# A change to a kernel

A Trainium2 kernel in raw Bass for eight cores. Each change is traced through the code before it is run; then its result is given, and at the end why.

## The inputs

From the reference program:

~~~python
kernel_name = 'mk_prb_d1_jaxref_1024_c22093'
def setup_inputs(seed: int = 0):
    np.random.seed(seed)
    _w = jnp.asarray
    def _L0_attn_setup():
        import jax, jax.numpy as jnp
        import numpy as np
        BSZ, T, DM, N = (8, 4096, 1024, 64)
        LN_EPS = 1e-05
        key = jax.random.key(seed)
        ks = jax.random.split(key, 7)
        return {'x': jax.random.normal(ks[0], (BSZ, T, DM), jnp.float32), 'log_A': jax.random.normal(ks[1], (DM, N), jnp.float32) * 0.01 - 4.0, 'B_param': jax.random.normal(ks[2], (DM, N), jnp.float32) * 0.01, 'C_param': jax.random.normal(ks[3], (DM, N), jnp.float32) * 0.01, 'D_param': jnp.ones((DM,), jnp.float32), 'log_dt': jax.random.normal(ks[4], (DM,), jnp.float32) * 0.01 - 4.0, 'ln_gamma': jnp.ones((DM,), jnp.float32), 'ln_beta': jnp.zeros((DM,), jnp.float32), 'W_out': jax.random.normal(ks[5], (DM, DM), jnp.float32) / np.sqrt(DM).astype(np.float32), 'b_out': jnp.zeros((DM,), jnp.float32)}
    _L0_attn_in = _L0_attn_setup()
    def _L0_ffn_setup():
        import jax, jax.numpy as jnp
        import numpy as np
        EMB = 1024
        FF = 4 * EMB
        def _ternary(w):
            scale = jnp.maximum(jnp.mean(jnp.abs(w)), 1e-08)
            w_t = jnp.clip(jnp.round(w / scale), -1.0, 1.0)
            return w + jax.lax.stop_gradient(w_t - w)
        key = jax.random.key(seed)
        kx, k1, k2, kb1, kb2 = jax.random.split(key, 5)
        x = jax.random.normal(kx, (4, 2048, EMB), dtype=jnp.float32)
        lim1 = 1.0 / np.sqrt(EMB)
        lim2 = 1.0 / np.sqrt(FF)
        W1 = jax.random.uniform(k1, (FF, EMB), jnp.float32, -lim1, lim1)
        b1 = jax.random.uniform(kb1, (FF,), jnp.float32, -lim1, lim1)
        W2 = jax.random.uniform(k2, (EMB, FF), jnp.float32, -lim2, lim2)
        b2 = jax.random.uniform(kb2, (EMB,), jnp.float32, -lim2, lim2)
        return {'x': x, 'W1': W1, 'b1': b1, 'W2': W2, 'b2': b2}
    _L0_ffn_in = _L0_ffn_setup()
    _d = {
        "L0_attn_x": _L0_attn_in["x"],
        "L0_attn_log_A": _L0_attn_in["log_A"],
        "L0_attn_B_param": _L0_attn_in["B_param"],
        "L0_attn_C_param": _L0_attn_in["C_param"],
        "L0_attn_D_param": _L0_attn_in["D_param"],
        "L0_attn_log_dt": _L0_attn_in["log_dt"],
        "L0_attn_ln_gamma": _L0_attn_in["ln_gamma"],
        "L0_attn_ln_beta": _L0_attn_in["ln_beta"],
        "L0_attn_W_out": _L0_attn_in["W_out"],
        "L0_attn_b_out": _L0_attn_in["b_out"],
        "L0_ffn_W1": _L0_ffn_in["W1"],
        "L0_ffn_b1": _L0_ffn_in["b1"],
        "L0_ffn_W2": _L0_ffn_in["W2"],
        "L0_ffn_b2": _L0_ffn_in["b2"],
    }
    _x0 = _d["L0_attn_x"]
    _d["L0_attn_x"] = jax.random.normal(jax.random.fold_in(jax.random.key(seed), 1), (8, 2048, 1024), dtype=_x0.dtype)
    del _x0
    return _d
~~~

## The kernel

This version passes the check below. Parts that the changes do not touch are left out, as marked.

~~~python
import math
import numpy as np
from contextlib import ExitStack
import concourse.bass as bass
import concourse.mybir as mybir
from concourse.bass_utils import run_bass_kernel_spmd
F32 = mybir.dt.float32
BF16 = mybir.dt.bfloat16
FP8 = mybir.dt.float8e4
U8 = mybir.dt.uint8
U32 = mybir.dt.uint32
AF = mybir.ActivationFunctionType
ALU = mybir.AluOpType
AX = mybir.AxisListType
T, D, NS, L, M, FF = 2048, 1024, 64, 128, 16, 4096
NU = 4
KX = 5
NKX = KX + 1
PAIRS = [(k, j) for k in range(NKX) for j in range(k + 1)]
NR = len(PAIRS)
NV = NR + NKX + 1
RW = 64
LAM0 = math.exp(-8.0)
TSn = 2048.0
EPS = 1e-5
NB, BT, NF, NP = 4, 512, 32, 16
ONE8, MINUS8 = 56.0, 184.0
NRES = 7
W1_ORDER = [7, 8, 9, 0, 10, 11, 1, 12, 13, 2, 14, 3, 4, 15, 5, 6]
W1_RANK = {p: i for i, p in enumerate(W1_ORDER)}
STREAM_SLOT = {7: 2, 8: 1, 9: 0, 10: 2, 11: 1, 12: 0, 13: 1, 14: 0, 15: 0}
STREAM_PREV = {10: 7, 11: 8, 12: 9, 13: 11, 14: 12, 15: 14}
STREAM_USE = {p: sum(1 for q in STREAM_SLOT if q < p and STREAM_SLOT[q] == STREAM_SLOT[p])
              for p in STREAM_SLOT}
NMR = 2 * NKX
CW = NU * 32 + (NKX - NU) * 64
RWID = 3 * 512 + 2 * 128
K_ORDER = [NU] + list(range(NU))
BC_ORDER = [NU] + list(range(NU))
NK = NU + 1
GROUPS = [[c] for c in range(4)] + [[c, c + 1] for c in range(4, M, 2)]
GROUP_OF = {c: g for g, cs in enumerate(GROUPS) for c in cs}
CUTS = [slice(0, 512), slice(512, 1024)]
LAST_CUTS = [slice(0, 512), slice(512, 768), slice(768, 1024)]
W2_ORDER = list(range(3, NP)) + [0, 1, 2]
def _bf16_pairs(a):
    bits = (np.ascontiguousarray(a, dtype=np.float32).view(np.uint32) >> 16).astype(np.uint16)
    return np.ascontiguousarray(bits).view(np.float32)
# ... lines 49 to 84 left out
def build_nc():
    nc = bass.Bass("TRN2", target_bir_lowering=False)
    def din(name, shape):
        return nc.dram_tensor(name, shape, F32, kind="ExternalInput")
# ... lines 89 to 104 left out
    out_t = nc.dram_tensor("out", [T, D], F32, kind="ExternalOutput")
    scr_yw = nc.dram_tensor("scr_yw", [T, D], F32)
    scr_t = nc.dram_tensor("scr_t", [128, 1], F32)
    cur = [16512]
    def place(size):
        at = cur[0]
        cur[0] = at + (size + 31) // 32 * 32
        assert cur[0] <= 229344, cur[0]
        return at
    def at(name, cols, dt, offset):
        return nc.alloc_sbuf_tensor_at(name, [128, cols], dt, offset=offset)
# ... lines 116 to 149 left out
    Va = [at(f"Va{i}", 8 * RW, BF16, a_H1 + 28672 + 1024 * i) for i in range(2)]
    S = at("S", 8 * NR, F32, a_H1 + 30720)
# ... lines 152 to 155 left out
    PF = at("PF", (NU + 1) * 128, F32, a_H2 + 28672)
    wv = [at("wv0", M * 128, BF16, a_H2 + 24576), at("wv1", M * 128, BF16, a_R)]
    PP = [at(f"PP{i}", (NU + 1) * 128, BF16, a_R + 4096 + 1280 * i) for i in range(2)]
# ... lines 159 to 184 left out
    cID = cIDf[:, :].bitcast(BF16)
    def small(name, cols, dt=F32):
        return at(name, cols, dt, place(cols * (2 if dt == BF16 else 4)))
    cst = small("cst", 4)
    bns = small("bns", M * 12)
    mv = small("mv", 2 * M)
    sd = small("sd", M)
    rstd = small("rstd", M)
    vt1 = small("vt1", M)
    y2 = small("y2", M)
    sd2 = small("sd2", M)
    rstd2 = small("rstd2", M)
    sa = small("sa", M)
    sb = small("sb", M)
    par = small("pars", NF + 24)
    b1s = par[:, 0:NF]
    gam8, bet8, D8 = (par[:, NF + 8 * i:NF + 8 * i + 8] for i in range(3))
    ab1 = small("ab1", NP)
    ab2 = small("ab2", NP)
    tot = small("tot", 4)
    thr = small("thr", 8)
    onesf = small("onesf", 128)
    dump = small("dump", 2)
# ... lines 208 to 210 left out
    pX = nc.alloc_psum_tensor("pX", [128, 1024], F32)
    pQ = nc.alloc_psum_tensor("pQ", [128, 1024], F32)
    pY = nc.alloc_psum_tensor("pY", [128, 1024], F32)
    pW = nc.alloc_psum_tensor("pW", [128, 1024], F32)
# ... lines 215 to 222 left out
    def sem(name):
        return st.enter_context(nc.semaphore(name))
    def out_psum(e, n, cs):
        return ptile[0][:, 0:256] if n == 2 else ptile[e % 4][:, cs]
    def bc_row(t, off, n=128, width=D):
        return bass.AP(t, off, [[0, n], [1, width]])
    with st:
# ... lines 230 to 266 left out
        s_gm = sem("s_gm")
        s_mrow = sem("s_mrow")
        s_mev = sem("s_mev")
        s_mom = sem("s_mom")
        s_var = sem("s_var")
        s_sq1 = sem("s_sq1")
        s_rs = sem("s_rs")
        s_rs2 = sem("s_rs2")
        s_PP = sem("s_PP")
        s_sq2 = sem("s_sq2")
        s_xn = sem("s_xn")
        s_T = sem("s_T")
        s_xTev = sem("s_xTev")
# ... lines 280 to 300 left out
        with nc.Block() as blk:
            @blk.sync
            def _(sy):
# ... lines 304 to 306 left out
                sy.wait_ge(d_abc, 16)
                def load_x(c):
                    sy.dma_start(gx[c][:, :],
                                 x_in.ap()[c * 128:(c + 1) * 128, :]).then_inc(d_x[c], 16)
                def load_wo(q):
                    sy.dma_start(wos[q][:, :], wo_in.ap()[q, :, :]).then_inc(d_wo[q], 16)
                def load_w1_sum(p):
# ... lines 314 to 325 left out
                    else:
# ... lines 327 to 331 left out
                        sy.dma_start(rw[sl][:, :], src).then_inc(d_rw[sl], 16)
                load_x(0)
                sy.dma_start(PF[:, :], cP_in.ap()).then_inc(d_PF, 16)
                sy.dma_start(cQ[:, :], cQ_in.ap()).then_inc(d_tab, 16)
                load_x(1)
                load_wo(0)
                load_wo(1)
                load_wo(2)
                load_x(2)
                load_wo(3)
                load_x(3)
                for n in range(NP):
                    load_w1_sum(W1_ORDER[n])
# ... lines 345 to 360 left out
                def load_w2_sum(i):
                    if i < 4:
                        sy.wait_ge(s_q1, 3 + i + 1)
                    else:
                        sy.wait_ge(s_ab2, i - 3)
                    sy.dma_start(kr[i % 4][:, :],
                                 w2_in.ap()[W2_ORDER[i], :, :]).then_inc(d_kr[i % 4], 16)
# ... lines 368 to 392 left out
                def load_xy(e):
                    sl = slice(e * 128, (e + 1) * 128)
                    if e >= 2:
                        sy.wait_ge(s_ep, e - 1)
                    else:
                        sy.wait_ge(s_q2, NP)
                    sy.dma_start(xr[e % 2][:, :], x_in.ap()[sl, :]).then_inc(d_xr[e % 2], 16)
                    sy.dma_start(yr[e % 2][:, :], scr_yw.ap()[sl, :]).then_inc(d_yr[e % 2], 16)
# ... lines 401 to 408 left out
                for i, cs in enumerate(LAST_CUTS):
                    sy.wait_ge(s_ep, M + i)
                    sy.dma_start(out_t.ap()[(M - 1) * 128:M * 128, cs],
                                 osb[1][:, cs]).then_inc(d_out[1], 16)
                sy.wait_ge(d_out[0], 16 * 8)
                sy.wait_ge(d_out[1], 16 * (7 + len(LAST_CUTS)))
            @blk.gpsimd
            def _(gp):
                gp.memset(Va[0][:, :], 0.0)
                gp.memset(Va[1][:, :], 0.0).then_inc(s_zero, 1)
                gp.memset(wv[0][:, :], 0.0)
                gp.memset(wv[1][:, :], 0.0).then_inc(s_zero, 1)
                gp.wait_ge(s_zero, 2)
                gp.dma_start(wv[0][0:NV, :], cWE_in.ap()).then_inc(d_we, 16)
                gp.dma_start(wv[1][RW:RW + NV, :], cWE_in.ap()).then_inc(d_we, 16)
                def load_x(c):
                    gp.wait_ge(s_xn, c - 3)
                    gp.dma_start(gx[c % 4][:, :],
                                 x_in.ap()[c * 128:(c + 1) * 128, :]).then_inc(d_xl[c % 4], 16)
                def store_yw(i):
                    gp.wait_ge(s_yWev, i + 1)
                    gp.dma_start(scr_yw.ap()[i * 128:(i + 1) * 128, :],
                                 yws[i % 2][:, :]).then_inc(d_yw[i % 2], 16)
                load_x(4)
                load_x(5)
                load_x(6)
                store_yw(0)
                load_x(7)
                store_yw(1)
                load_x(8)
                store_yw(2)
                load_x(9)
                load_x(10)
                store_yw(3)
                load_x(11)
                for i in range(4, M):
                    if i + 8 < M:
                        load_x(i + 8)
                    store_yw(i)
            @blk.scalar
            def _(ac):
                ac.wait_ge(s_cst, 1)
                ac.activation(dump[:, 0:1], cst[:, 0:1], AF.Exp)
                ac.dma_start(sel8f[0:2 * NU, :], cS_in.ap()).then_inc(d_sel, 16)
                ac.dma_start(gh[0:2 * NU, :], gh_in.ap()).then_inc(d_gh, 16)
# ... lines 454 to 457 left out
                ac.activation(dte[:, :], pY[:, 0:512], AF.Exp).then_inc(s_exp, 1)
                ac.wait_ge(d_lA, 16)
                ac.activation(lA[:, :], lA[:, :], AF.Exp).then_inc(s_exp, 1)
                ac.activation(dump[:, 1:2], cst[:, 0:1], AF.Sqrt, bias=cst[:, 2:3])
                mv3 = mv.ap().rearrange("p (c two) -> p c two", two=2)
                def gm_evict(i):
                    k = BC_ORDER[i]
                    ac.wait_ge(s_bc, i + 1)
                    ac.activation(gm[k][:, :], pB[i][:, :], AF.Copy, bias=0.0,
                                  scale=1.0).then_inc(s_gm, 1)
                def cast_wo(q):
                    ac.wait_ge(d_wo[q], 16)
                    ac.activation(woT[:, q * 2048:(q + 1) * 2048], wos[q][:, :], AF.Copy, bias=0.0,
                                  scale=1.0).then_inc(s_woa, 1)
                def sqrt1(g):
                    cs = slice(GROUPS[g][0], GROUPS[g][-1] + 1)
                    ac.wait_ge(s_var, g + 1)
                    ac.activation(sd.ap().unsqueeze(2)[:, cs, :], mv3[:, cs, 1:2], AF.Sqrt,
                                  bias=cst[:, 2:3]).then_inc(s_sq1, 1)
                def sqrt2(g):
                    cs = slice(GROUPS[g][0], GROUPS[g][-1] + 1)
                    ac.wait_ge(s_rs, g + 1)
                    ac.activation(sd2[:, cs], y2[:, cs], AF.Sqrt,
                                  bias=cst[:, 2:3]).then_inc(s_sq2, 1)
                def normalise(c):
                    ac.wait_ge(s_rs, GROUP_OF[c] + 1)
                    if c >= 4:
                        ac.wait_ge(s_Q, c - 3)
                        ac.wait_ge(s_u, NK * (c - 3))
                    ac.activation(xn[c % 4][:, :], gx[c % 4][:, :], AF.Identity,
                                  bias=sb[:, c:c + 1],
                                  scale=rstd[:, c:c + 1]).then_inc(s_xn, 1)
                def scale_PP(c):
                    if c == 1:
                        ac.wait_ge(d_PF, 16)
                    ac.wait_ge(s_rs2, GROUP_OF[c] + 1)
                    if c >= 2:
                        ac.wait_ge(s_ssm, c - 1)
                    ac.activation(PP[c % 2][:, :], PF[:, :], AF.Copy, bias=0.0,
                                  scale=rstd2[:, c:c + 1]).then_inc(s_PP, 1)
                def xT_evict(c):
                    ac.wait_ge(s_T, c + 1)
                    if c == 8:
                        ac.wait_ge(s_ab1, W1_RANK[10] + 1)
                    if c == 12:
                        ac.wait_ge(s_ab1, W1_RANK[13] + 1)
                    ac.activation(xT[:, c * 1024:(c + 1) * 1024], xbank[c % 2],
                                  AF.Copy, bias=0.0, scale=1.0).then_inc(s_xTev, 1)
                def VT_evict(c):
                    ac.wait_ge(s_vtr, c + 1)
                    if c >= 2:
                        ac.wait_ge(s_ssm, c - 1)
                    ac.activation(VTs[c % 2][:, :], vbank[:, 0:512], AF.Copy,
                                  bias=0.0, scale=1.0).then_inc(s_vt, 1)
                def abs1(n):
                    p = W1_ORDER[n]
                    if p >= NRES:
                        sl = STREAM_SLOT[p]
                        ac.wait_ge(d_rw[sl], 16 * (STREAM_USE[p] + 1))
                        src = dst = rw[sl]
                    else:
                        if p < 3:
                            ac.wait_ge(d_res1[p], 16)
                            src = res1[p]
                        else:
                            ac.wait_ge(d_kr[p - 3], 16)
                            src = kr[p - 3]
                        ac.wait_ge(s_ab1, n)
                        dst = junk
                    ac.activation(dst[:, :], src[:, :], AF.Abs,
                                  accum_out=ab1[:, n:n + 1]).then_inc(s_ab1, 1)
                def yT_evict(i):
                    ac.wait_ge(s_ssm, i + 1)
                    if i >= 2:
                        ac.wait_ge(s_wout, i - 1)
                    ac.activation(yT[i % 2][:, :], pS[i][:, :], AF.Copy,
                                  bias=0.0, scale=1.0).then_inc(s_yTev, 1)
                def yW_evict(i):
                    ac.wait_ge(s_wout, i + 1)
                    if i >= 2:
                        ac.wait_ge(d_yw[i % 2], 16 * (i // 2))
                    ac.activation(yws[i % 2][:, :], pO[i][:, :], AF.Copy,
                                  bias=0.0, scale=1.0).then_inc(s_yWev, 1)
                gm_evict(0)
                sqrt1(0)
                gm_evict(1)
                gm_evict(2)
                sqrt2(0)
                gm_evict(3)
                gm_evict(4)
                ac.activation(mrow[0:32, :], pQ[0:32, 512:1024], AF.Copy, bias=0.0,
                              scale=1.0).then_inc(s_mev, 1)
                cast_wo(0)
                xT_evict(0)
                sqrt1(1)
                ac.wait_ge(s_mrow, 2)
                ac.activation(mrow[32:64, :], pQ[32:64, 0:512], AF.Copy, bias=0.0,
                              scale=1.0).then_inc(s_mev, 1)
                sqrt2(1)
                normalise(1)
                scale_PP(1)
                VT_evict(0)
                xT_evict(1)
                cast_wo(1)
                yT_evict(0)
                VT_evict(1)
                sqrt1(2)
                yT_evict(1)
                sqrt2(2)
                normalise(2)
                scale_PP(2)
                sqrt1(3)
                VT_evict(2)
                yW_evict(0)
                xT_evict(2)
                sqrt2(3)
                normalise(3)
                scale_PP(3)
                yW_evict(1)
                yT_evict(2)
                xT_evict(3)
                VT_evict(3)
                abs1(0)
                yT_evict(3)
                sqrt1(4)
                normalise(4)
                sqrt2(4)
                yW_evict(2)
                xT_evict(4)
                normalise(5)
                VT_evict(4)
                abs1(1)
                yT_evict(4)
                xT_evict(5)
                sqrt1(5)
                normalise(6)
                sqrt2(5)
                VT_evict(5)
                abs1(2)
                yW_evict(3)
                xT_evict(6)
                normalise(7)
                abs1(3)
                sqrt1(6)
                for c in range(5, M):
                    yT_evict(c)
                    if c + 2 < M:
                        xT_evict(c + 2)
                    if c + 1 < M:
                        VT_evict(c + 1)
                    if c + 3 < M:
                        normalise(c + 3)
                    if c % 2 == 1 and c + 3 < M:
                        sqrt2(GROUP_OF[c + 3])
                    if c < M - 1:
                        abs1(c - 1)
                    if c >= M - 2:
                        abs1(c)
                    if c % 2 == 0 and c + 4 < M:
                        sqrt1(GROUP_OF[c + 4])
                    yW_evict(c - 1)
                yW_evict(M - 1)
                def gelu(b, f):
                    n = b * NF + f
                    ac.wait_ge(s_mm1, n + 1)
                    ac.activation(h[b][:, f * BT:(f + 1) * BT], pA[n % 8], AF.Gelu,
                                  bias=b1s[:, f:f + 1]).then_inc(s_gelu, 1)
                def abs2(i):
                    ac.wait_ge(d_kr[i % 4], 16 * (i // 4 + 2))
                    if i < 13:
                        dst = kr[i % 4]
                    else:
                        ac.wait_ge(s_ab2, i)
                        dst = junk
                    ac.activation(dst[:, :], kr[i % 4][:, :], AF.Abs,
                                  accum_out=ab2[:, i:i + 1]).then_inc(s_ab2, 1)
# ... lines 634 to 641 left out
            def _(dv):
# ... lines 643 to 655 left out
                mv3 = mv.ap().rearrange("p (c two) -> p c two", two=2)
                def stats(c):
                    if c < 4:
                        dv.wait_ge(d_x[c], 16)
                    else:
                        dv.wait_ge(d_xl[c % 4], 16 * (c // 4))
                    dv.bn_stats(bns[:, c * 12:c * 12 + 6], gx[c % 4][:, 0:512])
                    dv.bn_stats(bns[:, c * 12 + 6:c * 12 + 12], gx[c % 4][:, 512:1024])
                def aggregate(g):
                    for c in GROUPS[g]:
                        inst = dv.bn_aggr(mv[:, 2 * c:2 * c + 2], bns[:, 12 * c:12 * c + 12])
                    inst.then_inc(s_var, 1)
                def stats_group(g):
                    for c in GROUPS[g]:
                        stats(c)
                    dv.drain()
                    aggregate(g)
                def finish1(g):
                    cs = slice(GROUPS[g][0], GROUPS[g][-1] + 1)
                    dv.wait_ge(s_sq1, g + 1)
                    dv.reciprocal(rstd[:, cs], sd[:, cs])
                    dv.drain()
                    dv.tensor_tensor(vt1.ap().unsqueeze(2)[:, cs, :], mv3[:, cs, 1:2],
                                     rstd.ap().unsqueeze(2)[:, cs, :], ALU.mult)
                    dv.scalar_tensor_tensor(sb.ap().unsqueeze(2)[:, cs, :], mv3[:, cs, 0:1], -1.0,
                                            rstd.ap().unsqueeze(2)[:, cs, :],
                                            ALU.mult, ALU.mult)
                    dv.drain()
                    dv.tensor_tensor(y2[:, cs], vt1[:, cs], rstd[:, cs],
                                     ALU.mult).then_inc(s_rs, 1)
                    dv.tensor_scalar(sa[:, cs], rstd[:, cs], 1.0, None, ALU.add)
                def finish2(g):
                    cs = slice(GROUPS[g][0], GROUPS[g][-1] + 1)
                    dv.wait_ge(s_sq2, g + 1)
                    dv.reciprocal(rstd2[:, cs], sd2[:, cs]).then_inc(s_rs2, 1)
                    dv.drain()
                def cast_wo(q):
                    dv.wait_ge(d_wo[q], 16)
                    dv.tensor_copy(woT[:, q * 2048:(q + 1) * 2048],
                                   wos[q][:, :]).then_inc(s_wod, 1)
                def power(k):
                    dv.tensor_tensor(wk[k][:, :], wk[k - 1][:, :], lG[:, :],
                                     ALU.mult).then_inc(s_w, 1)
                dv.wait_ge(d_rows, 16)
                dv.tensor_tensor(rD[0:2, :], rows[0:2, 512:1024], rows[0:2, 1024:1536],
                                 ALU.mult).then_inc(s_rD, 1)
                dv.wait_ge(s_exp, 1)
                dv.wait_ge(d_abc, 16)
                dv.tensor_tensor(lB, lB, dte[:, :], ALU.mult)
                dv.drain()
                dv.tensor_tensor(wk[0][:, :], lC, lB, ALU.mult).then_inc(s_w, 1)
                dv.wait_ge(s_exp, 2)
                dv.tensor_tensor(lA[:, :], lA[:, :], dte[:, :], ALU.mult)
# ... lines 709 to 718 left out
                dv.wait_ge(d_gh, 16)
                dv.tensor_tensor(mrg[0:2 * NU, :], pQ[0:2 * NU, 512:1024], gh[0:2 * NU, :],
                                 ALU.mult).then_inc(s_mrg, 1)
                dv.drain()
                aggregate(0)
                power(4)
                finish1(0)
                dv.drain()
                dv.tensor_scalar(xn[0][:, :], gx[0][:, :], rstd[:, 0:1], sb[:, 0:1],
                                 ALU.mult, ALU.add).then_inc(s_xn, 1)
                dv.drain()
                v3 = [Va[i].ap().rearrange("p (b r) -> p b r", r=RW) for i in range(2)]
                m3 = mst.ap().rearrange("p (b r) -> p b r", r=NR)
                S3 = S.ap().rearrange("p (b r) -> p b r", r=NR)
                q3 = pQ[:, 0:8 * NR].rearrange("p (b r) -> p b r", r=NR)
                def state_factors():
                    mom = pQ[:, 512:512 + 8 * NKX].rearrange("p (k b) -> p k b", b=8)
                    dv.wait_ge(s_mom, 1)
                    dv.wait_ge(d_par, 16)
                    dv.wait_ge(s_zero, 1)
                    for i in range(2):
                        dv.tensor_tensor(
                            v3[i][:, :, NR:NR + NKX],
                            mom.rearrange("p k b -> p b k"),
                            bet8.unsqueeze(2).to_broadcast([128, 8, NKX]), ALU.mult)
                        dv.tensor_tensor(v3[i][:, :, NR + NKX:NR + NKX + 1],
                                         D8.unsqueeze(2), bet8.unsqueeze(2), ALU.mult)
                    for k in range(NKX):
                        r0 = k * (k + 1) // 2
                        inst = dv.tensor_tensor(
                            m3[:, :, r0:r0 + k + 1],
                            mom[:, k, :].unsqueeze(2).to_broadcast([128, 8, k + 1]),
                            gam8.unsqueeze(2).to_broadcast([128, 8, k + 1]), ALU.mult)
                    inst.then_inc(s_vm, 1)
                def scale_tables(c):
                    if c == GROUPS[GROUP_OF[c]][0]:
                        finish2(GROUP_OF[c])
                    if c == 0:
                        dv.wait_ge(d_PF, 16)
                        dv.wait_ge(d_tab, 16)
                    if c == 0 or c >= 4:
                        dv.tensor_scalar(PP[c % 2][:, :], PF[:, :], rstd2[:, c:c + 1], None,
                                         ALU.mult)
                    dv.tensor_scalar(cQs[c % 2][:, :], cQ[:, c * NR:(c + 1) * NR],
                                     rstd2[:, c:c + 1], None, ALU.mult)
                def product(c, k):
                    return dv.tensor_tensor(u[c % 2][k][:, :], xn[c % 4][:, :], gm[k][:, :],
                                            ALU.mult)
                def make_u(c):
                    dv.wait_ge(s_xn, c + 1)
                    if c >= 2:
                        dv.wait_ge(s_ssm, c - 1)
                    scale_tables(c)
                    for k in K_ORDER:
                        product(c, k).then_inc(s_u, 1)
                def make_V(c):
                    dv.wait_ge(s_Q, c)
                    if c == 1:
                        dv.tensor_copy(S3[:, :, :], q3).then_inc(s_S, 1)
                    else:
                        dv.tensor_tensor(S3[:, :, :], S3[:, :, :], q3, ALU.add).then_inc(s_S, 1)
                    dv.drain()
                    if c >= 2:
                        dv.wait_ge(s_vtr, c - 1)
                    dv.tensor_tensor(v3[c % 2][:, :, 0:NR], S3[:, :, :], m3[:, :, :],
                                     ALU.mult).then_inc(s_vm, 1)
                dv.wait_ge(s_gm, 1)
                product(0, NU)
                scale_tables(0)
                dv.drain().then_inc(s_u, 1)
                for k in range(NU):
                    dv.wait_ge(s_gm, BC_ORDER.index(k) + 1)
                    product(0, k).then_inc(s_u, 1)
                power(5)
                stats_group(1)
                finish1(1)
                cast_wo(2)
                state_factors()
                make_u(1)
                make_V(1)
                cast_wo(3)
                stats_group(2)
                make_V(2)
                finish1(2)
                stats_group(3)
                make_u(2)
                finish1(3)
                make_V(3)
                make_u(3)
                stats_group(4)
                finish1(4)
                make_V(4)
                make_u(4)
                stats_group(5)
                for c in range(4, M):
                    if c == 4:
                        finish1(5)
                    if c % 2 == 1 and c + 3 < M:
                        finish1(GROUP_OF[c + 3])
                    if c + 1 < M:
                        make_V(c + 1)
                        make_u(c + 1)
                    if c % 2 == 0 and c + 4 < M:
                        stats_group(GROUP_OF[c + 4])
                def set_threshold(src, o):
                    dv.tensor_scalar(thr[:, o:o + 1], src, 1.0 / (FF * D), 1e-8,
                                     ALU.mult, ALU.max)
                    dv.drain()
                    dv.tensor_scalar(thr[:, o + 1:o + 2], thr[:, o:o + 1], 0.5, None, ALU.mult)
                    dv.tensor_scalar(thr[:, o + 2:o + 3], thr[:, o:o + 1], -0.5, None, ALU.mult)
                    dv.drain()
                def quant(src, dst8, dstw, p, o, done):
# ... lines 831 to 839 left out
                dv.wait_ge(s_ab1, NP)
                dv.tensor_reduce(tot[:, 0:1], ab1[:, :], AX.X, ALU.add).then_inc(s_tot1, 1)
                dv.wait_ge(s_sc, 1)
                set_threshold(pQ[:, 0:1], 0)
# ... lines 844 to 853 left out
                dv.wait_ge(s_ab2, NP)
                dv.tensor_reduce(tot[:, 1:2], ab2[:, :], AX.X, ALU.add).then_inc(s_tot2, 1)
                dv.wait_ge(d_tb, 16)
                dv.tensor_reduce(tot[:, 2:3], tb[:, :], AX.X, ALU.add)
# ... lines 858 to 889 left out
            def _(te):
                def bc_pair(ps, k):
                    for hf in range(2):
                        r = 2 * k + hf
                        inst = te.matmul(ps[:, hf * 512:(hf + 1) * 512],
                                         sel8[0:2 * NU, r * 128:(r + 1) * 128], mrg[0:2 * NU, :],
                                         start=True, stop=True)
                    inst.then_inc(s_bc, 1)
                def transpose_x(c):
                    te.wait_ge(s_xn, c + 1)
                    if c >= 2:
                        te.wait_ge(s_xTev, c - 1)
                    for b in range(8):
                        inst = te.transpose(xbank[c % 2][:, b * 128:(b + 1) * 128],
                                            xn[c % 4][:, b * 128:(b + 1) * 128], cID[:, :])
                    inst.then_inc(s_T, 1)
                def chunk_Q(c):
                    te.wait_ge(s_u, NK * c + 1)
                    if c >= 1:
                        te.wait_ge(s_S, c)
                    for b in range(8):
                        inst = te.matmul(pQ[:, b * NR:(b + 1) * NR],
                                         xn[c % 4][:, b * 128:(b + 1) * 128], cQs[c % 2][:, :],
                                         start=True, stop=True)
                    inst.then_inc(s_Q, 1)
                def transpose_V(c):
                    te.wait_ge(s_vm, c + 1)
                    if c >= 1:
                        te.wait_ge(s_vt, c)
                    for i in range(4):
                        inst = te.transpose(vbank[:, i * 128:(i + 1) * 128],
                                            Va[c % 2][:, i * 128:(i + 1) * 128], cID[:, :])
                    inst.then_inc(s_vtr, 1)
                def ssm_local(c):
                    if c == 0:
                        te.wait_ge(s_gm, 3)
                    elif c == 1:
                        te.wait_ge(s_gm, NK)
                    else:
                        te.wait_ge(s_yTev, c)
                    if 1 <= c < 4:
                        te.wait_ge(s_PP, c)
                    for n, k in enumerate(K_ORDER):
                        te.wait_ge(s_u, NK * c + n + 1)
                        for b in range(8):
                            bs = slice(b * 128, (b + 1) * 128)
                            te.matmul(pS[c][:, bs], u[c % 2][k][:, bs],
                                      PP[c % 2][:, k * 128:(k + 1) * 128],
                                      start=(n == 0 and b % 4 == 0), stop=False)
                def ssm_state(c):
                    te.wait_ge(s_vt, c + 1)
                    for b in range(8):
                        inst = te.matmul(pS[c][:, b * 128:(b + 1) * 128],
                                         VTs[c % 2][:, (b // 2) * 128:(b // 2 + 1) * 128],
                                         wv[b % 2][:, c * 128:(c + 1) * 128],
                                         start=False, stop=(b % 4 == 3))
                    inst.then_inc(s_ssm, 1)
                def wout(i):
                    te.wait_ge(s_yTev, i + 1)
                    if i == M - 1:
                        te.wait_ge(s_xTev, M)
                    elif i >= 1:
                        te.wait_ge(s_yWev, i)
                    for hf in range(2):
                        if i == 0:
                            te.wait_ge([s_woa, s_wod][hf], 2)
                        for b in range(8):
                            q = hf * 4096 + b * 512
                            inst = te.matmul(pO[i][:, hf * 512:(hf + 1) * 512],
                                             yT[i % 2][:, b * 128:(b + 1) * 128],
                                             woT[:, q:q + 512],
                                             start=(b == 0), stop=(b == 7))
                    inst.then_inc(s_wout, 1)
# ... lines 963 to 970 left out
                inst.then_inc(s_bc, 1)
                def moment(k):
                    te.wait_ge(s_w, k + 1)
                    if k < NU:
                        inst = te.matmul(pQ[0:32, 512:1024], cC[:, k * 32:(k + 1) * 32],
                                         wk[k][:, :], start=(k == 0), stop=(k == NU - 1))
                    else:
                        o = NU * 32 + (k - NU) * 64
                        inst = te.matmul(pQ[0:64, 0:512], cC[:, o:o + 64], wk[k][:, :],
                                         start=(k == NU), stop=(k == NKX - 1))
                    if k in (NU - 1, NKX - 1):
                        inst.then_inc(s_mrow, 1)
                def moment_columns():
                    te.wait_ge(s_mev, 2)
                    te.wait_ge(d_cE, 16)
                    mom = pQ[:, 512:512 + 8 * NKX].rearrange("p (k h j) -> p j k h", h=2, j=4)
                    for j in range(4):
                        inst = te.matmul(mom[:, j, :, :], mrow[0:64, j * 128:(j + 1) * 128],
                                         cE[0:64, :], start=True, stop=True)
                    inst.then_inc(s_mom, 1)
                def keep_clock(n):
                    for _ in range(n):
                        te.matmul(pX[:, 512:640], Va[0][:, 0:128], Va[0][:, 0:128],
                                  start=True, stop=True)
                te.wait_ge(s_zero, 1)
                keep_clock(20)
                te.wait_ge(s_cC, 1)
                for k in range(NU):
                    moment(k)
                te.wait_ge(s_exp, 1)
                te.wait_ge(d_sel, 16)
# ... lines 1002 to 1006 left out
                bc_pair(pB[3], 2)
                te.wait_ge(s_gm, 2)
                bc_pair(pB[4], 3)
                moment(4)
                ssm_local(0)
                te.wait_ge(s_gm, 4)
                te.wait_ge(d_cid, 16)
                transpose_x(0)
                moment(5)
                moment_columns()
                chunk_Q(0)
                transpose_V(0)
                transpose_x(1)
                ssm_local(1)
                te.wait_ge(d_we, 32)
                ssm_state(0)
                chunk_Q(1)
                transpose_V(1)
                ssm_state(1)
                wout(0)
                transpose_V(2)
                transpose_x(2)
                wout(1)
                chunk_Q(2)
                ssm_local(2)
                ssm_state(2)
                transpose_x(3)
                transpose_V(3)
                chunk_Q(3)
                ssm_local(3)
                ssm_state(3)
                wout(2)
                transpose_x(4)
                transpose_V(4)
                chunk_Q(4)
                ssm_local(4)
                ssm_state(4)
                transpose_x(5)
                transpose_V(5)
                wout(3)
                transpose_x(6)
                for c in range(5, M):
                    if c + 1 < M:
                        chunk_Q(c)
                    ssm_local(c)
                    ssm_state(c)
                    if c + 2 < M:
                        transpose_x(c + 2)
                    if c + 1 < M:
                        transpose_V(c + 1)
                    wout(c - 1)
                te.wait_ge(s_S, M - 1)
                te.wait_ge(s_tot1, 1)
                te.matmul(pQ[:, 0:1], onesf[:, :], tot[:, 0:1],
                          start=True, stop=True).then_inc(s_sc, 1)
                wout(M - 1)
                def mm1(b, f):
                    n = b * NF + f
# ... lines 1065 to 1108 left out
def kernel(**inputs):
# ... lines 1110 to 1112 left out
    def halves(a):
        return a.reshape(2, 512, NS).transpose(0, 2, 1).reshape(128, 512)
    def cols(a):
        return a.reshape(8, 128).T
# ... lines 1117 to 1121 left out
    shared = {
# ... lines 1123 to 1128 left out
        "gh": np.ascontiguousarray(np.tile(f["L0_attn_ln_gamma"].reshape(2, 512), (NU, 1))),
# ... lines 1130 to 1153 left out
~~~

## The check

Each version is built for the chip and then run in the instruction-level simulator with its race detector on. The run must end, and the outputs must be finite and agree with the reference within bounds. A version can fail by a data race, a semaphore race, a deadlock, NaN or inf, wrong values, a read of memory that it has not written, or a refusal by the build. The simulator fills memory that was never written with NaN and refuses most reads of bytes that still belong to an earlier tile.

## Change 1, to the kernel above

~~~diff
--- before.py
+++ after.py
@@ -188,11 +188,10 @@
     cst = small("cst", 4)
     bns = small("bns", M * 12)
     mv = small("mv", 2 * M)
-    sd = small("sd", M)
     rstd = small("rstd", M)
     vt1 = small("vt1", M)
     y2 = small("y2", M)
-    sd2 = small("sd2", M)
+    nhalf = small("nhalf", 2)
     rstd2 = small("rstd2", M)
     sa = small("sa", M)
     sb = small("sb", M)
@@ -269,11 +268,9 @@
         s_mev = sem("s_mev")
         s_mom = sem("s_mom")
         s_var = sem("s_var")
-        s_sq1 = sem("s_sq1")
         s_rs = sem("s_rs")
         s_rs2 = sem("s_rs2")
         s_PP = sem("s_PP")
-        s_sq2 = sem("s_sq2")
         s_xn = sem("s_xn")
         s_T = sem("s_T")
         s_xTev = sem("s_xTev")
@@ -335,9 +332,9 @@
                 sy.dma_start(cQ[:, :], cQ_in.ap()).then_inc(d_tab, 16)
                 load_x(1)
                 load_wo(0)
+                load_x(2)
                 load_wo(1)
                 load_wo(2)
-                load_x(2)
                 load_wo(3)
                 load_x(3)
                 for n in range(NP):
@@ -414,6 +411,7 @@
                 sy.wait_ge(d_out[1], 16 * (7 + len(LAST_CUTS)))
             @blk.gpsimd
             def _(gp):
+                gp.memset(nhalf[:, :], -0.5)
                 gp.memset(Va[0][:, :], 0.0)
                 gp.memset(Va[1][:, :], 0.0).then_inc(s_zero, 1)
                 gp.memset(wv[0][:, :], 0.0)
@@ -421,6 +419,31 @@
                 gp.wait_ge(s_zero, 2)
                 gp.dma_start(wv[0][0:NV, :], cWE_in.ap()).then_inc(d_we, 16)
                 gp.dma_start(wv[1][RW:RW + NV, :], cWE_in.ap()).then_inc(d_we, 16)
+                mv3 = mv.ap().rearrange("p (c two) -> p c two", two=2)
+                def finish(g):
+                    gp.wait_ge(s_var, g + 1)
+                    cs = slice(GROUPS[g][0], GROUPS[g][-1] + 1)
+                    var = mv3[:, cs, 1:2]
+                    mean = mv3[:, cs, 0:1]
+                    r = rstd.ap().unsqueeze(2)[:, cs, :]
+                    v1 = vt1.ap().unsqueeze(2)[:, cs, :]
+                    n = len(GROUPS[g])
+                    gp.tensor_scalar(v1, var, EPS, None, ALU.add)
+                    gp.drain()
+                    gp.tensor_tensor(rstd[:, cs], vt1[:, cs], nhalf[:, 0:n], ALU.pow)
+                    gp.drain()
+                    gp.tensor_tensor(sb.ap().unsqueeze(2)[:, cs, :], mean, r, ALU.mult)
+                    gp.tensor_tensor(v1, var, r, ALU.mult)
+                    gp.drain()
+                    gp.tensor_scalar(sb[:, cs], sb[:, cs], -1.0, None, ALU.mult)
+                    gp.drain().then_inc(s_rs, 1)
+                    gp.tensor_tensor(y2[:, cs], vt1[:, cs], rstd[:, cs], ALU.mult)
+                    gp.tensor_scalar(sa[:, cs], rstd[:, cs], 1.0, None, ALU.add)
+                    gp.drain()
+                    gp.tensor_scalar(y2[:, cs], y2[:, cs], EPS, None, ALU.add)
+                    gp.drain()
+                    gp.tensor_tensor(rstd2[:, cs], y2[:, cs], nhalf[:, 0:n], ALU.pow)
+                    gp.drain().then_inc(s_rs2, 1)
                 def load_x(c):
                     gp.wait_ge(s_xn, c - 3)
                     gp.dma_start(gx[c % 4][:, :],
@@ -429,22 +452,29 @@
                     gp.wait_ge(s_yWev, i + 1)
                     gp.dma_start(scr_yw.ap()[i * 128:(i + 1) * 128, :],
                                  yws[i % 2][:, :]).then_inc(d_yw[i % 2], 16)
+                finish(0)
+                finish(1)
                 load_x(4)
                 load_x(5)
+                finish(2)
                 load_x(6)
                 store_yw(0)
+                finish(3)
                 load_x(7)
                 store_yw(1)
+                finish(4)
                 load_x(8)
                 store_yw(2)
                 load_x(9)
+                store_yw(3)
+                finish(GROUP_OF[6])
                 load_x(10)
-                store_yw(3)
-                load_x(11)
-                for i in range(4, M):
-                    if i + 8 < M:
-                        load_x(i + 8)
-                    store_yw(i)
+                for c in range(5, M + 1):
+                    store_yw(c - 1)
+                    if c + 6 < M:
+                        load_x(c + 6)
+                    if c % 2 == 1 and c + 3 < M:
+                        finish(GROUP_OF[c + 3])
             @blk.scalar
             def _(ac):
                 ac.wait_ge(s_cst, 1)
@@ -458,8 +488,6 @@
                 ac.activation(dte[:, :], pY[:, 0:512], AF.Exp).then_inc(s_exp, 1)
                 ac.wait_ge(d_lA, 16)
                 ac.activation(lA[:, :], lA[:, :], AF.Exp).then_inc(s_exp, 1)
-                ac.activation(dump[:, 1:2], cst[:, 0:1], AF.Sqrt, bias=cst[:, 2:3])
-                mv3 = mv.ap().rearrange("p (c two) -> p c two", two=2)
                 def gm_evict(i):
                     k = BC_ORDER[i]
                     ac.wait_ge(s_bc, i + 1)
@@ -469,16 +497,6 @@
                     ac.wait_ge(d_wo[q], 16)
                     ac.activation(woT[:, q * 2048:(q + 1) * 2048], wos[q][:, :], AF.Copy, bias=0.0,
                                   scale=1.0).then_inc(s_woa, 1)
-                def sqrt1(g):
-                    cs = slice(GROUPS[g][0], GROUPS[g][-1] + 1)
-                    ac.wait_ge(s_var, g + 1)
-                    ac.activation(sd.ap().unsqueeze(2)[:, cs, :], mv3[:, cs, 1:2], AF.Sqrt,
-                                  bias=cst[:, 2:3]).then_inc(s_sq1, 1)
-                def sqrt2(g):
-                    cs = slice(GROUPS[g][0], GROUPS[g][-1] + 1)
-                    ac.wait_ge(s_rs, g + 1)
-                    ac.activation(sd2[:, cs], y2[:, cs], AF.Sqrt,
-                                  bias=cst[:, 2:3]).then_inc(s_sq2, 1)
                 def normalise(c):
                     ac.wait_ge(s_rs, GROUP_OF[c] + 1)
                     if c >= 4:
@@ -538,84 +556,56 @@
                         ac.wait_ge(d_yw[i % 2], 16 * (i // 2))
                     ac.activation(yws[i % 2][:, :], pO[i][:, :], AF.Copy,
                                   bias=0.0, scale=1.0).then_inc(s_yWev, 1)
-                gm_evict(0)
-                sqrt1(0)
-                gm_evict(1)
-                gm_evict(2)
-                sqrt2(0)
-                gm_evict(3)
-                gm_evict(4)
+                for i in range(NK):
+                    gm_evict(i)
                 ac.activation(mrow[0:32, :], pQ[0:32, 512:1024], AF.Copy, bias=0.0,
                               scale=1.0).then_inc(s_mev, 1)
-                cast_wo(0)
                 xT_evict(0)
-                sqrt1(1)
                 ac.wait_ge(s_mrow, 2)
                 ac.activation(mrow[32:64, :], pQ[32:64, 0:512], AF.Copy, bias=0.0,
                               scale=1.0).then_inc(s_mev, 1)
-                sqrt2(1)
                 normalise(1)
                 scale_PP(1)
+                cast_wo(0)
                 VT_evict(0)
                 xT_evict(1)
                 cast_wo(1)
                 yT_evict(0)
                 VT_evict(1)
-                sqrt1(2)
+                normalise(2)
                 yT_evict(1)
-                sqrt2(2)
-                normalise(2)
                 scale_PP(2)
-                sqrt1(3)
                 VT_evict(2)
+                xT_evict(2)
                 yW_evict(0)
-                xT_evict(2)
-                sqrt2(3)
                 normalise(3)
                 scale_PP(3)
                 yW_evict(1)
+                abs1(0)
                 yT_evict(2)
+                VT_evict(3)
                 xT_evict(3)
-                VT_evict(3)
-                abs1(0)
                 yT_evict(3)
-                sqrt1(4)
                 normalise(4)
-                sqrt2(4)
+                abs1(1)
                 yW_evict(2)
+                VT_evict(4)
                 xT_evict(4)
                 normalise(5)
-                VT_evict(4)
-                abs1(1)
-                yT_evict(4)
-                xT_evict(5)
-                sqrt1(5)
-                normalise(6)
-                sqrt2(5)
-                VT_evict(5)
-                abs1(2)
-                yW_evict(3)
-                xT_evict(6)
-                normalise(7)
-                abs1(3)
-                sqrt1(6)
-                for c in range(5, M):
+                for c in range(4, M):
                     yT_evict(c)
-                    if c + 2 < M:
-                        xT_evict(c + 2)
                     if c + 1 < M:
                         VT_evict(c + 1)
-                    if c + 3 < M:
-                        normalise(c + 3)
-                    if c % 2 == 1 and c + 3 < M:
-                        sqrt2(GROUP_OF[c + 3])
+                        xT_evict(c + 1)
+                    if c == 4:
+                        abs1(2)
                     if c < M - 1:
                         abs1(c - 1)
                     if c >= M - 2:
                         abs1(c)
-                    if c % 2 == 0 and c + 4 < M:
-                        sqrt1(GROUP_OF[c + 4])
                     yW_evict(c - 1)
+                    if c + 2 < M:
+                        normalise(c + 2)
                 yW_evict(M - 1)
                 def gelu(b, f):
                     n = b * NF + f
@@ -670,25 +660,6 @@
                         stats(c)
                     dv.drain()
                     aggregate(g)
-                def finish1(g):
-                    cs = slice(GROUPS[g][0], GROUPS[g][-1] + 1)
-                    dv.wait_ge(s_sq1, g + 1)
-                    dv.reciprocal(rstd[:, cs], sd[:, cs])
-                    dv.drain()
-                    dv.tensor_tensor(vt1.ap().unsqueeze(2)[:, cs, :], mv3[:, cs, 1:2],
-                                     rstd.ap().unsqueeze(2)[:, cs, :], ALU.mult)
-                    dv.scalar_tensor_tensor(sb.ap().unsqueeze(2)[:, cs, :], mv3[:, cs, 0:1], -1.0,
-                                            rstd.ap().unsqueeze(2)[:, cs, :],
-                                            ALU.mult, ALU.mult)
-                    dv.drain()
-                    dv.tensor_tensor(y2[:, cs], vt1[:, cs], rstd[:, cs],
-                                     ALU.mult).then_inc(s_rs, 1)
-                    dv.tensor_scalar(sa[:, cs], rstd[:, cs], 1.0, None, ALU.add)
-                def finish2(g):
-                    cs = slice(GROUPS[g][0], GROUPS[g][-1] + 1)
-                    dv.wait_ge(s_sq2, g + 1)
-                    dv.reciprocal(rstd2[:, cs], sd2[:, cs]).then_inc(s_rs2, 1)
-                    dv.drain()
                 def cast_wo(q):
                     dv.wait_ge(d_wo[q], 16)
                     dv.tensor_copy(woT[:, q * 2048:(q + 1) * 2048],
@@ -722,8 +693,7 @@
                 dv.drain()
                 aggregate(0)
                 power(4)
-                finish1(0)
-                dv.drain()
+                dv.wait_ge(s_rs, 1)
                 dv.tensor_scalar(xn[0][:, :], gx[0][:, :], rstd[:, 0:1], sb[:, 0:1],
                                  ALU.mult, ALU.add).then_inc(s_xn, 1)
                 dv.drain()
@@ -751,8 +721,7 @@
                             gam8.unsqueeze(2).to_broadcast([128, 8, k + 1]), ALU.mult)
                     inst.then_inc(s_vm, 1)
                 def scale_tables(c):
-                    if c == GROUPS[GROUP_OF[c]][0]:
-                        finish2(GROUP_OF[c])
+                    dv.wait_ge(s_rs2, GROUP_OF[c] + 1)
                     if c == 0:
                         dv.wait_ge(d_PF, 16)
                         dv.wait_ge(d_tab, 16)
@@ -791,35 +760,28 @@
                     product(0, k).then_inc(s_u, 1)
                 power(5)
                 stats_group(1)
-                finish1(1)
-                cast_wo(2)
+                stats(2)
                 state_factors()
                 make_u(1)
                 make_V(1)
+                dv.drain()
+                aggregate(2)
+                make_V(2)
+                cast_wo(2)
                 cast_wo(3)
-                stats_group(2)
-                make_V(2)
-                finish1(2)
+                make_u(2)
                 stats_group(3)
-                make_u(2)
-                finish1(3)
                 make_V(3)
                 make_u(3)
                 stats_group(4)
-                finish1(4)
-                make_V(4)
-                make_u(4)
-                stats_group(5)
-                for c in range(4, M):
-                    if c == 4:
-                        finish1(5)
-                    if c % 2 == 1 and c + 3 < M:
-                        finish1(GROUP_OF[c + 3])
+                for c in range(3, M):
                     if c + 1 < M:
                         make_V(c + 1)
                         make_u(c + 1)
-                    if c % 2 == 0 and c + 4 < M:
-                        stats_group(GROUP_OF[c + 4])
+                    if c == 4:
+                        stats_group(GROUP_OF[6])
+                    if c >= 5 and c % 2 == 1 and c + 3 < M:
+                        stats_group(GROUP_OF[c + 3])
                 def set_threshold(src, o):
                     dv.tensor_scalar(thr[:, o:o + 1], src, 1.0 / (FF * D), 1e-8,
                                      ALU.mult, ALU.max)
@@ -990,7 +952,7 @@
                     inst.then_inc(s_mom, 1)
                 def keep_clock(n):
                     for _ in range(n):
-                        te.matmul(pX[:, 512:640], Va[0][:, 0:128], Va[0][:, 0:128],
+                        te.matmul(pQ[:, 0:128], Va[0][:, 0:128], Va[0][:, 0:128],
                                   start=True, stop=True)
                 te.wait_ge(s_zero, 1)
                 keep_clock(20)
@@ -1007,53 +969,46 @@
                 bc_pair(pB[3], 2)
                 te.wait_ge(s_gm, 2)
                 bc_pair(pB[4], 3)
-                moment(4)
+                keep_clock(8)
                 ssm_local(0)
                 te.wait_ge(s_gm, 4)
                 te.wait_ge(d_cid, 16)
                 transpose_x(0)
+                moment(4)
                 moment(5)
                 moment_columns()
                 chunk_Q(0)
+                transpose_x(1)
                 transpose_V(0)
-                transpose_x(1)
                 ssm_local(1)
                 te.wait_ge(d_we, 32)
                 ssm_state(0)
                 chunk_Q(1)
                 transpose_V(1)
                 ssm_state(1)
-                wout(0)
                 transpose_V(2)
                 transpose_x(2)
+                wout(0)
+                chunk_Q(2)
                 wout(1)
-                chunk_Q(2)
                 ssm_local(2)
                 ssm_state(2)
+                transpose_V(3)
                 transpose_x(3)
-                transpose_V(3)
                 chunk_Q(3)
                 ssm_local(3)
                 ssm_state(3)
                 wout(2)
+                transpose_V(4)
                 transpose_x(4)
-                transpose_V(4)
-                chunk_Q(4)
-                ssm_local(4)
-                ssm_state(4)
-                transpose_x(5)
-                transpose_V(5)
-                wout(3)
-                transpose_x(6)
-                for c in range(5, M):
+                for c in range(4, M):
                     if c + 1 < M:
                         chunk_Q(c)
                     ssm_local(c)
                     ssm_state(c)
-                    if c + 2 < M:
-                        transpose_x(c + 2)
                     if c + 1 < M:
                         transpose_V(c + 1)
+                        transpose_x(c + 1)
                     wout(c - 1)
                 te.wait_ge(s_S, M - 1)
                 te.wait_ge(s_tot1, 1)
~~~

### Trace

1. Diff in order.
- Smalls: `sd`, `sd2` go, `nhalf` (2 columns) comes. Semaphores `s_sq1`, `s_sq2` go.
- Sync: `load_x(2)` moves ahead of `load_wo(1)`.
- GpSimd: memset of `nhalf`; `finish(g)` writes `rstd`, `vt1`, `sb`, `y2`, `sa`, `rstd2` and increments `s_rs`, `s_rs2`; loads and stores reordered.
- ScalarE: no Sqrt; `cast_wo`, `normalise`, `xT_evict`, `abs1` reordered.
- VectorE: no `finish1`/`finish2`; waits on `s_rs`, `s_rs2`; `stats`, `cast_wo`, `make_u`/`make_V` reordered.
- TensorE: `keep_clock` writes `pQ[:, 0:128]`, 8 more before `ssm_local(0)`; `moment(4)`, `transpose_x`, `transpose_V`, `wout` moved.

2. Arithmetic of `finish`. vt1 = var+EPS; rstd = vt1^-0.5; sb = mean·rstd, then times -1; vt1 = var·rstd; y2 = vt1·rstd + EPS; rstd2 = y2^-0.5. The old code took sqrt(y2 + EPS) with bias `cst[:, 2:3]` and then the reciprocal: the same value. Each dependent pair has `gp.drain()` between. Does the rewrite of `vt1` overtake the pow that reads it? A drain separates them. `sa` is written before the drain that carries `s_rs2`. All operands are SBUF fp32, so the ban on GpSimd in PSUM is not touched. `nhalf[:, 0:n]` has n at most 2. The Trainium skill does not say whether pow is allowed on GpSimd; nothing printed refuses it.

3. Who writes `nhalf` before the first read? `gp.memset(nhalf[:, :], -0.5)` is on the same engine, and the first `gp.drain()` of `finish(0)` lies between. The Trainium skill warns that consecutive Pool instructions are no barrier between Q7 cores, but each core here reads only its own partitions.

4. Cross-engine reads of statistics. `mv` is read after `gp.wait_ge(s_var, g + 1)`. `s_var` counts groups in order: aggregate(0), stats_group(1), aggregate(2), stats_group(3), 4, then 5 at c=4, 6 at c=5, 7 at 7, 8 at 9, 9 at 11. `stats(2)` precedes its aggregate with `dv.drain()` between. ScalarE `normalise` waits `s_rs`, `scale_PP` waits `s_rs2`; VectorE waits `s_rs` 1 for `xn[0]` and `s_rs2` in every `scale_tables`. Each has a wait. The last, `s_rs2` 10 at c=14, also orders `sa` before later VectorE use.

5. `s_xn` has two incrementers, VectorE for chunk 0 and ScalarE afterwards. Can normalise(1) come first? It needs `s_rs` 2, from finish(1), from `s_var` 2, which VectorE issues after the `xn[0]` instruction and a drain. Order holds.

6. Start-up cycle hunt. aggregate(0) → finish(0) → `xn[0]` → transpose_x(0) → xT_evict(0). moment(4) needs `s_w` 5 (power(4), before `s_rs` wait); moment(5) needs power(5), after the five products, which need gm_evict 5. ScalarE runs those, mrow, xT_evict(0), then `s_mrow` 2. moment_columns then waits `s_mev` 2, giving `s_mom` to state_factors. transpose_x(1), now before transpose_V(0), needs `s_xn` 2 from normalise(1), which needs only finish(1). It moves on.

7. Chunk 2. finish(2) sits after load_x(5) (`s_xn` 2) and needs aggregate(2), after make_V(1) (`s_Q` 1). TensorE does chunk_Q(1), V(1), ssm_state(1), transpose_V(2) (`s_vm` 3, `s_vt` 2), transpose_x(2) (`s_xn` 3). ScalarE reaches normalise(2) after VT_evict(1), which needs transpose_V(1) only. wout(0) needs `s_wod` 2; both casts now follow make_V(2), which needs `s_Q` 2, already earlier on TensorE. Then chunk_Q(2) needs make_u(2), with `s_rs2` 3. No ring.

8. Chunks 3 and 4 on the GpSimd queue. load_x(6) `s_xn` 3; store_yw(0) needs yW_evict(0), placed before normalise(3); finish(3) needs stats_group(3), after make_u(2). store_yw(1) needs yW_evict(1), placed before normalise(4); finish(4) needs stats_group(4), after make_u(3), with loads 4 and 5 issued. load_x(8) needs normalise(4), store_yw(2) needs yW_evict(2) just after it. load_x(9) needs normalise(5). Closes.

9. Steady loop. At ScalarE c=4: yT(4), VT(5), xT(5), abs, yW(3), normalise(6). finish(5) follows store_yw(3) and needs `s_var` 6, after make_u(5), which needs `s_xn` 6. At GpSimd c=5: store 4, load 11 (`s_xn` 8, normalise(7) at ScalarE c=5), finish(6) with `s_var` 7 from VectorE c=5; normalise(8) at ScalarE c=6 gets `s_rs` 7. At c=7: store 6, load 13 (`s_xn` 10 = normalise(9), ScalarE c=7), finish(7) before normalise(10) at c=8. Last: c=9 loads 15; c=11 does finish(9); c=16 stores 15. Every load 4..15 and store 0..15 occurs once, and stats(14), stats(15) at c=11 have their data.

10. Overwrites. normalise(c) reuses `xn[c % 4]` after `s_Q` c-3 and `s_u`. Is transpose_x(c-4) before chunk_Q(c-4) on TensorE? For 0 to 4 by the printed list, afterwards by the loop tail: yes, and matmuls complete in order. Refill of `gx` waits `s_xn` c-3, whose normalise depends on statistics of the same chunk. `cQs` and `PP` reuse waits `s_ssm` c-1. `yws` waits `d_yw`.

11. PSUM. Does `keep_clock(8)` damage anything? It writes pQ bank 0. moment(4) and moment(5) now both come later with nothing in that bank between; the k<4 moments that ScalarE reads are in the other bank. ScalarE reads `pQ[32:64, 0:512]` before `s_mev` 2, which gates moment_columns and hence chunk_Q(0). `Va[0]` is rewritten only after `s_mom`. pS/pO/xbank definitions are left out, but wout(1) still precedes ssm_local(2), wout(2) still follows ssm_local(3), and the `s_yTev`, `s_yWev`, `s_xTev` waits remain.

12. `abs1` runs 0,1, then 2,3 at c=4, one each up to 13 and 14 at c=14, 15 at c=15: sixteen. xT_evict(8) at c=7 needs 5, six are issued; xT_evict(12) at c=11 needs 9, ten are issued. Neither self-blocks. The first-use waits of `load_w1_sum` are partly left out; the casts moved later, so an unseen proxy wait on `wos` or an abs placed too early is the open risk.

13. Removed names `sd`, `sd2`, `s_sq1`, `s_sq2`: all printed users are gone. Space shrinks. The riskiest new access is the read of `rstd`/`sb` by other engines, closed by `gp.drain().then_inc(s_rs, 1)`. No fault found on the printed lines; a pass is the forecast, with the hidden W1 load waits and pow on GpSimd as residue.

Verdict before the run: it passes the check (chance of passing: 77 in 100).

### Result

The version passed the check. It also gave the right result on a Trainium2 chip.

## Why change 1 passed

A near version failed with a data race:

~~~text
PsumBankConflict: PSUM bank conflict (core 0): PE WRITE(pX) and the earlier Activation READ(pX) both use PSUM bank 1, partitions 0-31, and nothing orders them: the earlier instruction is Activation instruction #12 and engine PE is only synchronized with Activation instructions through #10.
Prior Instruction I-636 : ACT Activation out=[dt.bfloat16@gm2_94_set:[[1024, 128], [1, 1024]]] in=[dt.float32@pX_set:[[1024, 128], [1, 1024]], 0, 1, 0] func=ActivationFunctionType.Copy  update:S[s_gm]++1
[cut]
~~~

From that version to this one:

~~~diff
--- before.py
+++ after.py
@@ -953,5 +953,5 @@
                 def keep_clock(n):
                     for _ in range(n):
-                        te.matmul(pX[:, 512:640], Va[0][:, 0:128], Va[0][:, 0:128],
+                        te.matmul(pQ[:, 0:128], Va[0][:, 0:128], Va[0][:, 0:128],
                                   start=True, stop=True)
                 te.wait_ge(s_zero, 1)
~~~

The easiest place to break was `keep_clock(8)`, newly placed before `ssm_local(0)`. In the near version it wrote `pX[:, 512:640]`, PSUM bank 1. TensorE had just issued `bc_pair(pB[3], 2)`, waited `te.wait_ge(s_gm, 2)`, and issued `bc_pair(pB[4], 3)`.

`BC_ORDER` is 4, 0, 1, 2, 3, so gm2 is filled by `gm_evict(3)`, the fourth `s_gm` increment. The message names it: Activation #12, output `gm2_94`, reading pX, while PE is synchronized only through #10, which is `gm_evict(1)`. No wait that covers it comes before `keep_clock(8)`: `ssm_local(0)` first waits for `s_gm` 3, and `te.wait_ge(s_gm, 4)` comes after `ssm_local(0)`. The dummy matmul could therefore also overwrite columns 512 to 639 before that read.

In the kernel before the change the only printed call of `keep_clock` was `keep_clock(20)`. It ran before every `bc_pair` on the same engine.

Now `te.matmul(pQ[:, 0:128], ...)` writes bank 0 of pQ. The printed accesses of pQ near it, the `mrg` product, the first four moments and ScalarE's copy into `mrow[0:32, :]`, use columns 512 to 1023. The first later printed use of bank 0 is `moment(4)`, on TensorE with `start=True`.

The deciding rule, ordering any two engines on one bank and quadrant, is in the message and in the Trainium skill's PSUM page.

The trace in hindsight. Step 11 decided it: it asked whether `keep_clock(8)` damages anything and closed pQ bank 0 with the later `moment(4)` and `moment(5)`. It did not ask why the target left pX, where gm2's source was still unread. No step is found false. The counts in steps 4, 9 and 12 recompute: `s_var` reaches 10, loads 4 to 15, sixteen `abs1` calls with six and ten issued before the two `xT_evict` waits.

Step 11 leaned on left-out definitions of pS, pO and xbank, step 12 on partly left-out W1 load waits, and step 2 left pow on GpSimd open. The result settles these for this version, on the simulator and on the chip run.

To carry over. When dummy matmuls that keep the clock up are added later in a TensorE stream, list the bank's contents at that point and check that every other engine's read of it is covered by a wait already passed.
